# A change to a kernel

A Trainium2 kernel in raw Bass. Each change is traced through the code before it is run; then its result is given, and at the end why.

## The kernel

This version passes the check below.

~~~python
from contextlib import ExitStack
import numpy as np
import concourse.bass as bass
from concourse import mybir
F32 = mybir.dt.float32
F32R = mybir.dt.float32r
ALU = mybir.AluOpType
ACT = mybir.ActivationFunctionType
AX = mybir.AxisListType
P = 128
EPS = 1e-8
def rotation_terms():
    w, x, y, z = range(4)
    B = [[(w, 1), (x, 1), (y, 1), (z, 1)],
         [(x, -1), (w, 1), (z, -1), (y, 1)],
         [(y, -1), (z, 1), (w, 1), (x, -1)],
         [(z, -1), (y, -1), (x, 1), (w, 1)]]
    J = [[0, -1, -1, -1], [1, 0, -1, 1], [1, 1, 0, -1], [1, -1, 1, 0]]
    component = np.zeros((4, 4, 4), int)
    sign = np.zeros((4, 4, 4), np.float32)
    for o in range(4):
        for c in range(4):
            terms = [B[o][c]] + [(B[k][c][0], J[o][k] * B[k][c][1]) for k in range(4) if k != o]
            for t, (q, s) in enumerate(terms):
                component[o, c, t], sign[o, c, t] = q, s
    return component, sign
def adaln_ffn(nc, x, small, W1_first, W1_rest, W2, b2, out):
    n_batch, n_seq, C = x.shape
    F = W1_first.shape[2] + W1_rest.shape[2]
    LANES = C // 4
    BLOCK = 512
    N_BLOCKS = n_batch * n_seq // BLOCK
    LAST = N_BLOCKS - 1
    TT = BLOCK // P
    SQ = 32
    QUADS = P // SQ
    KC = C // P
    FT = F // P
    SLOTS = 4
    LAG = 2
    N_QUAT = 4 + 16 + 1
    NE = (small.shape[1] - KC * N_QUAT - 16 - FT) // KC
    WARM_UP = 7
    CHUNK = 2 * P
    N_CHUNKS = F // CHUNK
    W2_TILES = 2
    assert C == KC * P == CHUNK and KC == 2 and FT == 2 * N_CHUNKS and N_CHUNKS == 4
    x_blocks = x.rearrange("a (b p j) c -> (a b) p j c", p=P, j=TT)
    x_squares = x.rearrange("a (b t n) (q c) -> (a b) q t n c", t=SQ, n=QUADS * TT, q=QUADS)
    out_blocks = out.rearrange("a (b p j) c -> (a b) p j c", p=P, j=TT)
    with ExitStack() as ctx:
        def sb(name, shape, dt=F32):
            return ctx.enter_context(nc.sbuf_tensor(name, shape, dt))
        def sem(name):
            return ctx.enter_context(nc.semaphore(name))
        ident = sb("ident", [P, P])
        lane_eye = sb("lane_eye", [P, SQ])
        AT_SIGNS = KC * N_QUAT
        AT_ROUTER = AT_SIGNS + 16
        AT_B1 = AT_ROUTER + KC * NE
        quats = sb("quats", [P, AT_B1 + FT])
        lane_quats = quats[:, 0:AT_SIGNS].rearrange("p (k n) -> p k n", k=KC)
        left_terms = lane_quats[:, :, 0:4]
        right_terms = lane_quats[:, :, 4:20]
        gate = lane_quats[:, :, 20:21]
        signs = quats[:, AT_SIGNS:AT_ROUTER]
        wr_cols = quats[:, AT_ROUTER:AT_B1].rearrange("p (k e) -> p k e", k=KC)
        b1_cols = quats[:, AT_B1:]
        squares = sb("squares", [P, KC, 2 + 1 + 4 + 1])
        norms = sb("norms", [P, 2, KC])
        inv_norms = sb("inv_norms", [P, 2, KC])
        minus_half = sb("minus_half", [P, 2, KC])
        signed = sb("signed", [P, KC, 16])
        terms = sb("terms", [P, KC * 4, 4])
        M = sb("M", [P, KC, 4])
        gated = sb("gated", [P, KC, 4])
        R_raw = sb("R_raw", [P, KC * 4, SQ])
        inv_both = sb("inv_both", [P, KC])
        R = sb("R", [P, KC * 4, SQ])
        w1_raw = sb("w1_raw", [P, KC, F])
        b2_all = sb("b2_all", [P, C])
        w2 = sb("w2", [P, FT, C])
        w1_hi = sb("w1_hi", [P, KC, F], F32R)
        w1_lo = sb("w1_lo", [P, KC, F], F32R)
        wr_wide = sb("wr_wide", [P, KC, SQ])
        w2_parts = sb("w2_parts", [P, FT, 2, C], F32R)
        x_in = sb("x_in", [P, TT, C])
        x_sq = sb("x_sq", [P, QUADS * TT, LANES])
        xT = sb("xT", [P, KC, BLOCK])
        xT_hi = [sb(f"xT_hi{i}", [P, KC, BLOCK], F32R) for i in range(2)]
        xT_lo = [sb(f"xT_lo{i}", [P, KC, BLOCK], F32R) for i in range(2)]
        h_all = sb("h_all", [P, SLOTS, BLOCK])
        h_hi = sb("h_hi", [P, SLOTS, BLOCK], F32R)
        h_lo = sb("h_lo", [P, SLOTS, BLOCK], F32R)
        logits_wide = sb("logits_wide", [P, TT, SQ])
        logits = logits_wide[:, :, 0:NE]
        logit_max = sb("logit_max", [P, TT])
        shifted = sb("shifted", [P, TT, NE])
        e_const = sb("e_const", [P, 1])
        exps = sb("exps", [P, TT, NE])
        exp_sum = sb("exp_sum", [P, TT])
        inv_sum = sb("inv_sum", [P, TT])
        prob = sb("prob", [P, TT])
        rest = sb("rest", [P, TT, C])
        part = sb("part", [P, TT, C])
        y = sb("y", [P, TT, C])
        warm = sb("warm", [P, P])
        gelu_scratch = sb("gelu_scratch", [P, 1])
        acc = [ctx.enter_context(nc.psum_tensor(f"acc{j}", [P, 512], F32)) for j in range(TT)]
        acc_high = [bank[:, 0:C] for bank in acc]
        acc_low = [bank[:, C:2 * C] for bank in acc]
        pre = [ctx.enter_context(nc.psum_tensor(f"pre{i}", [P, 512], F32)) for i in range(2)]
        lT_bank = ctx.enter_context(nc.psum_tensor("lT_bank", [P, 512], F32))
        extra = ctx.enter_context(nc.psum_tensor("extra", [P, 512], F32))
        logitsT = lT_bank[:, 0:P].rearrange("p (j t) -> p j t", j=TT)
        HALF = BLOCK // 2
        xT_ps = [bank[:, :].rearrange("p (k t) -> p k t", k=KC) for bank in acc[2:]]
        wr_ps = extra[:, 0:KC * NE].rearrange("p (k e) -> p k e", k=KC)
        first_fold_banks = [bank[:, 0:CHUNK] for bank in acc[:KC]]
        fold_banks = [None] + [bank[:, :].rearrange("p (k f) -> p k f", k=KC) for bank in (lT_bank, extra, acc[3])]
        q_loaded = sem("q_loaded")
        first_x_loaded = [sem(f"first_x_loaded{i}") for i in range(2)]
        w1_loaded = [sem(f"w1_loaded{i}") for i in range(2)]
        w2_loaded = [sem(f"w2_loaded{i}") for i in range(FT // W2_TILES)]
        b2_loaded = sem("b2_loaded")
        x_loaded = sem("x_loaded")
        x_sq_loaded = sem("x_sq_loaded")
        stored = sem("stored")
        warm_zeroed = sem("warm_zeroed")
        zeroed = sem("zeroed")
        ident_ready = sem("ident_ready")
        consts_ready = sem("consts_ready")
        wr_padded = sem("wr_padded")
        step = sem("step")
        norms_ready = sem("norms_ready")
        inv_norms_ready = sem("inv_norms_ready")
        R_raw_ready = sem("R_raw_ready")
        R_ready = sem("R_ready")
        folded = sem("folded")
        wr_folded = sem("wr_folded")
        wr_ready = sem("wr_ready")
        xT_copied = sem("xT_copied")
        w1_first_hi_ready = sem("w1_first_hi_ready")
        w1_first_lo_ready = sem("w1_first_lo_ready")
        w1_hi_ready = sem("w1_hi_ready")
        w1_lo_ready = sem("w1_lo_ready")
        w2_hi_ready = sem("w2_hi_ready")
        w2_lo_ready = sem("w2_lo_ready")
        first_x_turned = sem("first_x_turned")
        x_turned = sem("x_turned")
        xT_hi_ready = sem("xT_hi_ready")
        xT_lo_ready = sem("xT_lo_ready")
        logitsT_done = sem("logitsT_done")
        logits_turned = sem("logits_turned")
        max_ready = sem("max_ready")
        shifted_ready = sem("shifted_ready")
        exps_ready = sem("exps_ready")
        sum_ready = sem("sum_ready")
        inv_sum_ready = sem("inv_sum_ready")
        prob_ready = sem("prob_ready")
        rest_ready = sem("rest_ready")
        pre_done = sem("pre_done")
        h_hi_ready = sem("h_hi_ready")
        h_ready = sem("h_ready")
        h_lo_ready = sem("h_lo_ready")
        acc_done = sem("acc_done")
        tile_done = sem("tile_done")
        part_ready = sem("part_ready")
        y_ready = sem("y_ready")
        block = ctx.enter_context(nc.Block())
        def chunk(i):
            return slice(i * CHUNK, (i + 1) * CHUNK)
        def store(engine, j):
            engine.wait_ge(y_ready, TT * LAST + j + 1)
            engine.dma_start(out_blocks[LAST, :, j, :], y[:, j, :]).then_inc(stored, 16)
        @block.sync
        def _(sp):
            sp.dma_start(w1_raw[:, :, chunk(0)], W1_first).then_inc(w1_loaded[0], 16)
            for i in range(2):
                tiles = slice(i * TT // 2, (i + 1) * TT // 2)
                sp.dma_start(x_in[:, tiles, :], x_blocks[0, :, tiles, :]).then_inc(first_x_loaded[i], 16)
            sp.dma_start(w1_raw[:, :, CHUNK:], W1_rest).then_inc(w1_loaded[1], 16)
            for i in range(FT // W2_TILES):
                tiles = slice(i * W2_TILES, (i + 1) * W2_TILES)
                sp.dma_start(w2[:, tiles, :], W2[i]).then_inc(w2_loaded[i], 16)
            def load_squares(b):
                for q in range(QUADS):
                    sp.dma_start(x_sq[q * SQ:(q + 1) * SQ, :, :], x_squares[b, q]).then_inc(x_sq_loaded, 16)
            load_squares(1)
            sp.dma_start(b2_all[:, :], b2.to_broadcast([P, C])).then_inc(b2_loaded, 16)
            for b in range(N_BLOCKS):
                if b > 0:
                    sp.wait_ge(y_ready, TT * b)
                    sp.dma_start(out_blocks[b - 1], y[:, :, :]).then_inc(stored, 16)
                if b + 2 < N_BLOCKS:
                    sp.wait_ge(x_turned, KC * (b + 1))
                    load_squares(b + 2)
                if b < LAST:
                    sp.wait_ge(rest_ready, TT * (b + 1))
                    sp.dma_start(x_in[:, :, :], x_blocks[b + 1]).then_inc(x_loaded, 16)
            for j in range(0, TT, 2):
                store(sp, j)
            sp.wait_ge(stored, 16 * (LAST + TT))
        @block.gpsimd
        def _(pool):
            nc.gpsimd.memset(ident[:, :], 0.0).then_inc(zeroed, 1)
            pool.wait_ge(zeroed, 1)
            nc.gpsimd.affine_select(out=ident[:, :], in_=ident[:, :], compare_op=ALU.not_equal, fill=1.0,
                                    base=0, pattern=[[-1, P]], channel_multiplier=1).then_inc(ident_ready, 1)
            nc.gpsimd.memset(minus_half[:, :, :], -0.5).then_inc(consts_ready, 1)
            nc.gpsimd.memset(e_const[:, :], float(np.e)).then_inc(consts_ready, 1)
            nc.gpsimd.memset(wr_wide[:, :, :], 0.0).then_inc(wr_padded, 1)
            pool.wait_ge(consts_ready, 2)
            pool.wait_ge(norms_ready, 2)
            nc.gpsimd.tensor_tensor(inv_norms[:, :, :], norms[:, :, :], minus_half[:, :, :],
                                    ALU.pow).then_inc(inv_norms_ready, 1)
            for b in range(N_BLOCKS):
                pool.wait_ge(max_ready, b + 1)
                nc.gpsimd.tensor_tensor(shifted[:, :, :], logits,
                                        logit_max[:, :].unsqueeze(2).to_broadcast([P, TT, NE]),
                                        ALU.subtract).then_inc(shifted_ready, 1)
                pool.wait_ge(shifted_ready, b + 1)
                nc.gpsimd.tensor_tensor(exps[:, :, :], e_const[:, :].unsqueeze(2).to_broadcast([P, TT, NE]),
                                        shifted[:, :, :], ALU.pow).then_inc(exps_ready, 1)
        @block.scalar
        def _(act):
            act.dma_start(quats[:, :], small).then_inc(q_loaded, 16)
            act.wait_ge(warm_zeroed, 1)
            nc.scalar.activation(gelu_scratch[:, :], warm[:, 0:1], ACT.Gelu)
            def split_x(b, k):
                act.wait_ge(x_turned, KC * (b - 1) + k + 1)
                nc.scalar.activation(xT_hi[b % 2][:, k, :], xT[:, k, :], ACT.Copy).then_inc(xT_hi_ready, 1)
            def split_first_x(half):
                act.wait_ge(first_x_turned, half + 1)
                nc.scalar.activation(xT_hi[0][:, :, half * HALF:(half + 1) * HALF], xT_ps[half],
                                     ACT.Copy).then_inc(xT_hi_ready, 1)
            def split_w1(i):
                act.wait_ge(folded, KC * (i + 1))
                nc.scalar.activation(w1_hi[:, :, chunk(i)], fold_banks[i], ACT.Copy).then_inc(w1_hi_ready, 1)
            def take_router():
                act.wait_ge(wr_folded, 1)
                act.wait_ge(wr_padded, 1)
                nc.scalar.activation(wr_wide[:, :, 0:NE], wr_ps, ACT.Copy).then_inc(wr_ready, 1)
            def copy_first_x(half):
                act.wait_ge(xT_lo_ready, half + 1)
                nc.scalar.activation(xT[:, :, half * HALF:(half + 1) * HALF], xT_ps[half],
                                     ACT.Copy).then_inc(xT_copied, 1)
            def gelu(b, f):
                act.wait_ge(pre_done, FT * b + f + 1)
                if f >= SLOTS:
                    act.wait_ge(acc_done, (FT - 1) * b + f + 1 - SLOTS)
                elif b > 0 and f == SLOTS - 1:
                    act.wait_ge(tile_done, TT * b)
                elif b > 0:
                    act.wait_ge(acc_done, (FT - 1) * (b - 1) + FT + f + 1 - SLOTS)
                s = f % SLOTS
                nc.scalar.activation(h_hi[:, s, :], pre[f % 2][:, :], ACT.Gelu,
                                     bias=b1_cols[:, f:f + 1]).then_inc(h_hi_ready, 1)
                if b == 0 and f == 0:
                    split_w1(1)
                nc.scalar.activation(h_all[:, s, :], pre[f % 2][:, :], ACT.Gelu,
                                     bias=b1_cols[:, f:f + 1]).then_inc(h_ready, 1)
            for half in range(2):
                split_first_x(half)
            take_router()
            for half in range(2):
                copy_first_x(half)
            for b in range(N_BLOCKS):
                for f in range(FT):
                    gelu(b, f)
                    if b == 0 and f == 0:
                        split_w1(2)
                        split_w1(3)
                    if f == 4 and b < LAST:
                        for k in range(KC):
                            split_x(b + 1, k)
            for j in range(1, TT, 2):
                store(act, j)
        @block.vector
        def _(dve):
            nc.vector.memset(warm[:, :], 0.0).then_inc(warm_zeroed, 1)
            nc.vector.memset(squares[:, :, :], EPS).then_inc(step, 1)
            dve.wait_ge(ident_ready, 1)
            nc.vector.tensor_reduce(lane_eye[:, :], ident[:, :].rearrange("p (o l) -> p l o", l=SQ),
                                    AX.X, ALU.add).then_inc(step, 1)
            dve.wait_ge(q_loaded, 16)
            dve.wait_ge(step, 2)
            nc.vector.tensor_tensor(squares[:, :, 0:2], left_terms[:, :, 0:2], left_terms[:, :, 0:2],
                                    ALU.mult).then_inc(step, 1)
            nc.vector.tensor_tensor(squares[:, :, 3:7], right_terms[:, :, ::4], right_terms[:, :, ::4],
                                    ALU.mult).then_inc(step, 1)
            nc.vector.tensor_tensor(signed[:, :, :], right_terms, signs.unsqueeze(1).to_broadcast([P, KC, 16]),
                                    ALU.mult).then_inc(step, 1)
            dve.wait_ge(step, 4)
            nc.vector.tensor_reduce(norms[:, 0, :], squares[:, :, 0:3], AX.X, ALU.add).then_inc(norms_ready, 1)
            nc.vector.tensor_reduce(norms[:, 1, :], squares[:, :, 3:8], AX.X, ALU.add).then_inc(norms_ready, 1)
            dve.wait_ge(step, 5)
            for k in range(KC):
                nc.vector.tensor_tensor(terms[:, 4 * k:4 * k + 4, :],
                                        signed[:, k, :].rearrange("p (c t) -> p c t", t=4),
                                        left_terms[:, k, :].unsqueeze(1).to_broadcast([P, 4, 4]),
                                        ALU.mult).then_inc(step, 1)
            dve.wait_ge(step, 7)
            nc.vector.tensor_reduce(M[:, :, :].rearrange("p k c -> p (k c)"), terms[:, :, :],
                                    AX.X, ALU.add).then_inc(step, 1)
            dve.wait_ge(step, 8)
            nc.vector.tensor_tensor(gated[:, :, :], M[:, :, :], gate.to_broadcast([P, KC, 4]),
                                    ALU.mult).then_inc(step, 1)
            dve.wait_ge(step, 9)
            nc.vector.tensor_tensor(R_raw[:, :, :], lane_eye[:, :].unsqueeze(1).to_broadcast([P, KC * 4, SQ]),
                                    gated[:, :, :].rearrange("p k c -> p (k c)").unsqueeze(2)
                                    .to_broadcast([P, KC * 4, SQ]), ALU.mult).then_inc(R_raw_ready, 1)
            dve.wait_ge(inv_norms_ready, 1)
            nc.vector.tensor_tensor(inv_both[:, :], inv_norms[:, 0, :], inv_norms[:, 1, :],
                                    ALU.mult).then_inc(step, 1)
            dve.wait_ge(R_raw_ready, 1)
            dve.wait_ge(step, 10)
            for k in range(KC):
                mine = slice(4 * k, 4 * k + 4)
                nc.vector.tensor_scalar(R[:, mine, :], R_raw[:, mine, :], inv_both[:, k:k + 1], None,
                                        ALU.mult).then_inc(R_ready, 1)
            def split_x(b, k):
                dve.wait_ge(xT_hi_ready, KC * b + k + 1)
                nc.vector.tensor_tensor(xT_lo[b % 2][:, k, :], xT[:, k, :],
                                        xT_hi[b % 2][:, k, :].bitcast(F32), ALU.subtract).then_inc(xT_lo_ready, 1)
            def split_first_x(half):
                tokens = slice(half * HALF, (half + 1) * HALF)
                dve.wait_ge(xT_hi_ready, half + 1)
                nc.vector.tensor_tensor(xT_lo[0][:, :, tokens], xT_ps[half], xT_hi[0][:, :, tokens].bitcast(F32),
                                        ALU.subtract).then_inc(xT_lo_ready, 1)
            def first_w1_high(k):
                dve.wait_ge(folded, k + 1)
                nc.vector.tensor_scalar(w1_hi[:, k, chunk(0)], first_fold_banks[k], inv_both[:, k:k + 1], None,
                                        ALU.mult).then_inc(w1_first_hi_ready, 1)
            def first_w1_low(k):
                dve.wait_ge(w1_first_hi_ready, k + 1)
                nc.vector.scalar_tensor_tensor(
                    out=w1_lo[:, k, chunk(0)], in0=first_fold_banks[k], scalar=inv_both[:, k:k + 1],
                    in1=w1_hi[:, k, chunk(0)].bitcast(F32), op0=ALU.mult,
                    op1=ALU.subtract).then_inc(w1_first_lo_ready, 1)
            def split_w1(i):
                dve.wait_ge(w1_hi_ready, i)
                nc.vector.tensor_tensor(w1_lo[:, :, chunk(i)], fold_banks[i], w1_hi[:, :, chunk(i)].bitcast(F32),
                                        ALU.subtract).then_inc(w1_lo_ready, 1)
            def split_w2(i):
                tiles = slice(i * W2_TILES, (i + 1) * W2_TILES)
                dve.wait_ge(w2_loaded[i], 16)
                nc.vector.tensor_copy(w2_parts[:, tiles, 0, :], w2[:, tiles, :]).then_inc(w2_hi_ready, 1)
                dve.wait_ge(w2_hi_ready, i + 1)
                nc.vector.tensor_tensor(w2_parts[:, tiles, 1, :], w2[:, tiles, :],
                                        w2_parts[:, tiles, 0, :].bitcast(F32), ALU.subtract).then_inc(w2_lo_ready, 1)
            def turn_x(b):
                dve.wait_ge(x_sq_loaded, 16 * QUADS * b)
                for k in range(KC):
                    nc.vector.transpose(xT[:, k, :].rearrange("p (j t s) -> p j s t", j=TT, s=QUADS),
                                        x_sq[:, :, k::KC].rearrange("p (s j) c -> p j s c", j=TT)
                                        ).then_inc(x_turned, 1)
            def low_hidden(b, f):
                s = f % SLOTS
                dve.wait_ge(h_ready, FT * b + f + 1)
                nc.vector.tensor_tensor(h_lo[:, s, :], h_all[:, s, :], h_hi[:, s, :].bitcast(F32),
                                        ALU.subtract).then_inc(h_lo_ready, 1)
            def logits_of(b):
                dve.wait_ge(logitsT_done, b + 1)
                for s in range(QUADS):
                    rows = slice(s * SQ, (s + 1) * SQ)
                    nc.vector.transpose(logits_wide[rows, :, :], logitsT[rows, :, :]).then_inc(logits_turned, 1)
                dve.wait_ge(logits_turned, QUADS * (b + 1))
                nc.vector.tensor_reduce(logit_max[:, :], logits, AX.X, ALU.max).then_inc(max_ready, 1)
            def probability(b):
                dve.wait_ge(exps_ready, b + 1)
                nc.vector.tensor_reduce(exp_sum[:, :], exps[:, :, :], AX.X, ALU.add).then_inc(sum_ready, 1)
                dve.wait_ge(sum_ready, b + 1)
                nc.vector.reciprocal(inv_sum[:, :], exp_sum[:, :]).then_inc(inv_sum_ready, 1)
                dve.wait_ge(inv_sum_ready, b + 1)
                nc.vector.tensor_tensor(prob[:, :], exps[:, :, NE - 1], inv_sum[:, :], ALU.mult).then_inc(prob_ready, 1)
                dve.wait_ge(prob_ready, b + 1)
            def bias_and_x(b, j):
                if b == 0:
                    dve.wait_ge(b2_loaded, 16)
                    dve.wait_ge(first_x_loaded[j * 2 // TT], 16)
                else:
                    dve.wait_ge(x_loaded, 16 * b)
                nc.vector.scalar_tensor_tensor(
                    out=rest[:, j, :], in0=b2_all[:, :], scalar=prob[:, j:j + 1], in1=x_in[:, j, :],
                    op0=ALU.mult, op1=ALU.add).then_inc(rest_ready, 1)
            def finish(b):
                if b > 0:
                    dve.wait_ge(stored, 16 * b)
                dve.wait_ge(rest_ready, TT * (b + 1))
                for j in range(TT):
                    dve.wait_ge(tile_done, TT * b + j + 1)
                    more = rest
                    if b < LAST:
                        nc.vector.scalar_tensor_tensor(
                            out=part[:, j, :], in0=acc_low[j], scalar=prob[:, j:j + 1], in1=rest[:, j, :],
                            op0=ALU.mult, op1=ALU.add).then_inc(part_ready, 1)
                        dve.wait_ge(part_ready, TT * b + j + 1)
                        more = part
                    nc.vector.scalar_tensor_tensor(
                        out=y[:, j, :], in0=acc_high[j], scalar=prob[:, j:j + 1], in1=more[:, j, :],
                        op0=ALU.mult, op1=ALU.add).then_inc(y_ready, 1)
            for k in range(KC):
                first_w1_high(k)
            for k in range(KC):
                first_w1_low(k)
            for half in range(2):
                split_first_x(half)
            split_w2(0)
            split_w1(1)
            for b in range(N_BLOCKS):
                if b > 0:
                    finish(b - 1)
                low_hidden(b, 0)
                if b == 0:
                    split_w1(2)
                    split_w1(3)
                    low_hidden(b, 1)
                    split_w2(1)
                    logits_of(b)
                else:
                    logits_of(b)
                    low_hidden(b, 1)
                low_hidden(b, 2)
                if b == 0:
                    split_w2(2)
                    low_hidden(b, 3)
                if b < LAST:
                    turn_x(b + 1)
                if b == 0:
                    split_w2(3)
                else:
                    low_hidden(b, 3)
                low_hidden(b, 4)
                if b < LAST:
                    for k in range(KC):
                        split_x(b + 1, k)
                probability(b)
                bias_and_x(b, 0)
                bias_and_x(b, 1)
                low_hidden(b, 5)
                bias_and_x(b, 2)
                bias_and_x(b, 3)
                low_hidden(b, 6)
                low_hidden(b, 7)
            finish(LAST)
        @block.tensor
        def _(pe):
            pe.wait_ge(warm_zeroed, 1)
            for _ in range(WARM_UP):
                nc.tensor.matmul(lT_bank[:, 0:P], warm[:, :], warm[:, :], start=True, stop=True)
            def fold(i):
                pe.wait_ge(w1_loaded[min(i, 1)], 16)
                if i == 2:
                    pe.wait_ge(wr_ready, 1)
                elif i == 3:
                    pe.wait_ge(xT_lo_ready, 2)
                    pe.wait_ge(xT_copied, 2)
                for k in range(KC):
                    nc.tensor.matmul(first_fold_banks[k] if i == 0 else fold_banks[i][:, k, :],
                                     (R_raw if i == 0 else R)[:, 4 * k:4 * k + 4, :], w1_raw[:, k, chunk(i)],
                                     start=True, stop=True).then_inc(folded, 1)
            def fold_router():
                pe.wait_ge(R_ready, KC)
                for k in range(KC):
                    last = nc.tensor.matmul(wr_ps[:, k, :], R[:, 4 * k:4 * k + 4, :], wr_cols[:, k, :],
                                            start=True, stop=True)
                last.then_inc(wr_folded, 1)
            def router(b):
                if b == 0:
                    pe.wait_ge(wr_ready, 1)
                    pe.wait_ge(xT_copied, 2)
                    pe.wait_ge(w1_lo_ready, 1)
                else:
                    pe.wait_ge(logits_turned, QUADS * b)
                    pe.wait_ge(x_turned, KC * b)
                tokens = xT[:, :, :].rearrange("p k (j s t) -> p k s j t", j=TT, s=QUADS)
                for k in range(KC):
                    for s in range(QUADS):
                        last = nc.tensor.matmul(lT_bank[s * SQ:(s + 1) * SQ, 0:P], wr_wide[:, k, :],
                                                tokens[:, k, s, :, :], start=(k == 0), stop=(k == KC - 1),
                                                tile_position=(0, s * SQ))
                last.then_inc(logitsT_done, 1)
            def opening():
                def products(w, part_of_x, half, f, ends=False):
                    tokens = slice(half * HALF, (half + 1) * HALF)
                    for k in range(KC):
                        last = nc.tensor.matmul(pre[f][:, tokens], w[:, k, f * P:(f + 1) * P], part_of_x[0][:, k, tokens],
                                                start=(w is w1_hi and part_of_x is xT_hi and half == 0 and k == 0),
                                                stop=(ends and k == KC - 1), skip_group_check=True)
                    return last
                pe.wait_ge(w1_first_hi_ready, KC)
                for half in range(2):
                    pe.wait_ge(xT_hi_ready, half + 1)
                    for f in range(2):
                        products(w1_hi, xT_hi, half, f)
                    if half == 0:
                        pe.wait_ge(w1_first_lo_ready, KC)
                    for f in range(2):
                        products(w1_lo, xT_hi, half, f)
                for f in range(2):
                    for half in range(2):
                        pe.wait_ge(xT_lo_ready, half + 1)
                        last = products(w1_hi, xT_lo, half, f, ends=True)
                    last.then_inc(pre_done, 1)
            def first_product(b, f):
                if b == 0 and f % 2 == 0:
                    pe.wait_ge(w1_lo_ready, f // 2)
                pe.wait_ge(h_ready, FT * b + f - 1)
                bank = pre[f % 2]
                cols = slice(f * P, (f + 1) * P)
                hi, lo = xT_hi[b % 2], xT_lo[b % 2]
                steps = [(w1_hi, hi, 0), (w1_hi, lo, 0), (w1_hi, hi, 1), (w1_hi, lo, 1), (w1_lo, hi, 0), (w1_lo, hi, 1)]
                for n, (w, part_of_x, k) in enumerate(steps):
                    last = nc.tensor.matmul(bank[:, :], w[:, k, cols], part_of_x[:, k, :],
                                            start=(n == 0), stop=(n == len(steps) - 1))
                last.then_inc(pre_done, 1)
            def high(b, f, j):
                rows = h_hi[:, f % SLOTS, j * P:(j + 1) * P]
                if b < LAST:
                    nc.tensor.matmul(acc[j][:, :], rows, w2_parts[:, f, :, :], start=(f == 0), stop=False)
                else:
                    nc.tensor.matmul(acc_high[j], rows, w2_parts[:, f, 0, :], start=(f == 0), stop=False)
                    nc.tensor.matmul(acc_high[j], rows, w2_parts[:, f, 1, :], start=False, stop=False)
            def low(b, f, j):
                return nc.tensor.matmul(acc_high[j], h_lo[:, f % SLOTS, j * P:(j + 1) * P], w2_parts[:, f, 0, :],
                                        start=False, stop=(f == FT - 1))
            def second_product(b, f):
                if b == 0 and f % W2_TILES == 0:
                    pe.wait_ge(w2_lo_ready, f // W2_TILES + 1)
                pe.wait_ge(h_hi_ready, FT * b + f + 1)
                if f == FT - 1:
                    pe.wait_ge(h_lo_ready, FT * b + f + 1)
                    for j in range(TT):
                        high(b, f, j)
                        low(b, f, j).then_inc(tile_done, 1)
                    return
                for j in range(TT):
                    if f == 0 and b == 0 and j == 3:
                        pe.wait_ge(w1_lo_ready, 3)
                    if f == 0 and b > 0:
                        pe.wait_ge(y_ready, TT * (b - 1) + j + 1)
                    high(b, f, j)
                pe.wait_ge(h_lo_ready, FT * b + f + 1)
                for j in range(TT):
                    last = low(b, f, j)
                last.then_inc(acc_done, 1)
            pe.wait_ge(R_raw_ready, 1)
            fold(0)
            pe.wait_ge(ident_ready, 1)
            channels = x_in[:, :, :].rearrange("p j (m k) -> p j k m", k=KC)
            for half in range(2):
                pe.wait_ge(first_x_loaded[half], 16)
                for k in range(KC):
                    for j in range(TT // 2):
                        last = nc.tensor.transpose(xT_ps[half][:, k, j * P:(j + 1) * P],
                                                   channels[:, half * TT // 2 + j, k], ident[:, :])
                last.then_inc(first_x_turned, 1)
            fold_router()
            opening()
            for i in range(1, N_CHUNKS):
                fold(i)
            for b in range(N_BLOCKS):
                for f in range(FT):
                    if b > 0 or f > 1:
                        first_product(b, f)
                    if b == 0 and f == LAG:
                        router(0)
                    if b > 0 and f == 0:
                        second_product(b - 1, FT - 1)
                    if f >= LAG:
                        second_product(b, f - LAG)
                second_product(b, FT - 2)
                if b < LAST:
                    router(b + 1)
            second_product(LAST, FT - 1)
def kernel(**inputs):
    import concourse.bacc as _bacc
    from concourse.bass_utils import run_bass_kernel_spmd as _run
    q_right = np.asarray(inputs["L0_cond_q_right"])
    n_quat, lanes = q_right.shape
    n_experts, hidden = inputs["L0_ffn_b1"].shape
    component, sign = rotation_terms()
    by_lane = [np.reshape(a, (-1, lanes // 2, 2)) for a in
               (inputs["cond_256"], q_right, inputs["L0_cond_spectral_gate"])]
    left, right, gate = [a.transpose(1, 2, 0) for a in by_lane]
    quat_rows = np.concatenate([np.concatenate(
        [left[:, :, [0, 1, 1, 1]], right[:, :, component[o].reshape(16)], gate], axis=2) for o in range(n_quat)])
    sign_rows = np.repeat(sign.reshape(n_quat, 16), lanes // 2, axis=0)
    router = np.reshape(np.transpose(inputs["L0_ffn_Wr"]), (P, -1))
    b1 = np.reshape(inputs["L0_ffn_b1"][n_experts - 1], (-1, P)).T
    W1 = np.reshape(inputs["L0_ffn_W1"][n_experts - 1], (P, 2, hidden))
    W2 = np.reshape(inputs["L0_ffn_W2"][n_experts - 1], (-1, 2, P, W1.shape[0] * 2)).transpose(0, 2, 1, 3)
    arrays = {
        "x": inputs["x"],
        "small": np.concatenate([quat_rows.reshape(P, -1), sign_rows, router, b1], axis=1),
        "W1_first": W1[:, :, :2 * P],
        "W1_rest": W1[:, :, 2 * P:],
        "W2": W2,
        "b2": inputs["L0_ffn_b2"][n_experts - 1:],
    }
    arrays = {name: np.ascontiguousarray(a) for name, a in arrays.items()}
    nc = _bacc.Bacc("TRN2", target_bir_lowering=False, num_devices=1)
    args = [nc.dram_tensor(f"in_{name}", a.shape, mybir.dt.from_np(a.dtype), kind="ExternalInput").ap()
            for name, a in arrays.items()]
    out = nc.dram_tensor("out", arrays["x"].shape, F32, kind="ExternalOutput").ap()
    adaln_ffn(nc, *args, out)
    r = _run(nc, [{f"in_{name}": a for name, a in arrays.items()}], core_ids=[0])
    return r.results[0]["out"]
~~~

## The check

Each version is built for the chip and then run in the instruction-level simulator with its race detector on. The run must end, and the outputs must be finite and agree with the reference within bounds. A version can fail by a data race, a semaphore race, a deadlock, NaN or inf, wrong values, a read of memory that it has not written, or a refusal by the build. The simulator fills memory that was never written with NaN and refuses most reads of bytes that still belong to an earlier tile. The race detector takes semaphore waits and drains, with what follows from them, as order. Queue order serves between TensorE's matmuls and transposes, except in the row-tile case below; on another engine it does not order a compute instruction's write after an earlier compute instruction's read, whatever the distance. It also counts as data races, when nothing orders them, two engines on one PSUM bank and 32-partition quadrant, reads included; two matmuls from different row tiles of one tiling mode into one bank and quadrant; and two Pool instructions in which different Q7 cores both read or both write the same 16 partitions, the cores being counted from each operand's start partition. A wait on an engine's compute instruction covers its earlier compute instructions. Most reads of SBUF or PSUM bytes last written under another tensor's name are refused, padding included.

## Change 1, to the kernel above

~~~diff
--- before.py
+++ after.py
@@ -38,6 +38,7 @@
     FT = F // P
     SLOTS = 4
     LAG = 2
+    SINGLE = 5
     N_QUAT = 4 + 16 + 1
     NE = (small.shape[1] - KC * N_QUAT - 16 - FT) // KC
     WARM_UP = 7
@@ -384,22 +385,34 @@
                 nc.vector.scalar_tensor_tensor(
                     out=rest[:, j, :], in0=b2_all[:, :], scalar=prob[:, j:j + 1], in1=x_in[:, j, :],
                     op0=ALU.mult, op1=ALU.add).then_inc(rest_ready, 1)
+            def add_low(b, j):
+                nc.vector.scalar_tensor_tensor(
+                    out=part[:, j, :], in0=acc_low[j], scalar=prob[:, j:j + 1], in1=rest[:, j, :],
+                    op0=ALU.mult, op1=ALU.add).then_inc(part_ready, 1)
+            def add_high(j):
+                nc.vector.scalar_tensor_tensor(
+                    out=y[:, j, :], in0=acc_high[j], scalar=prob[:, j:j + 1], in1=part[:, j, :],
+                    op0=ALU.mult, op1=ALU.add).then_inc(y_ready, 1)
             def finish(b):
                 if b > 0:
                     dve.wait_ge(stored, 16 * b)
                 dve.wait_ge(rest_ready, TT * (b + 1))
                 for j in range(TT):
                     dve.wait_ge(tile_done, TT * b + j + 1)
-                    more = rest
-                    if b < LAST:
-                        nc.vector.scalar_tensor_tensor(
-                            out=part[:, j, :], in0=acc_low[j], scalar=prob[:, j:j + 1], in1=rest[:, j, :],
-                            op0=ALU.mult, op1=ALU.add).then_inc(part_ready, 1)
-                        dve.wait_ge(part_ready, TT * b + j + 1)
-                        more = part
-                    nc.vector.scalar_tensor_tensor(
-                        out=y[:, j, :], in0=acc_high[j], scalar=prob[:, j:j + 1], in1=more[:, j, :],
-                        op0=ALU.mult, op1=ALU.add).then_inc(y_ready, 1)
+                    add_low(b, j)
+                    dve.wait_ge(part_ready, TT * b + j + 1)
+                    add_high(j)
+            def last_lows():
+                dve.wait_ge(acc_done, (FT - 1) * LAST + SINGLE)
+                dve.wait_ge(rest_ready, TT * N_BLOCKS)
+                for j in range(TT):
+                    add_low(LAST, j)
+            def finish_last():
+                dve.wait_ge(stored, 16 * LAST)
+                dve.wait_ge(part_ready, TT * N_BLOCKS)
+                for j in range(TT):
+                    dve.wait_ge(tile_done, TT * LAST + j + 1)
+                    add_high(j)
             for k in range(KC):
                 first_w1_high(k)
             for k in range(KC):
@@ -441,9 +454,11 @@
                 low_hidden(b, 5)
                 bias_and_x(b, 2)
                 bias_and_x(b, 3)
+                if b == LAST:
+                    last_lows()
                 low_hidden(b, 6)
                 low_hidden(b, 7)
-            finish(LAST)
+            finish_last()
         @block.tensor
         def _(pe):
             pe.wait_ge(warm_zeroed, 1)
@@ -517,14 +532,17 @@
                 last.then_inc(pre_done, 1)
             def high(b, f, j):
                 rows = h_hi[:, f % SLOTS, j * P:(j + 1) * P]
-                if b < LAST:
+                if b < LAST or f < SINGLE:
                     nc.tensor.matmul(acc[j][:, :], rows, w2_parts[:, f, :, :], start=(f == 0), stop=False)
                 else:
-                    nc.tensor.matmul(acc_high[j], rows, w2_parts[:, f, 0, :], start=(f == 0), stop=False)
-                    nc.tensor.matmul(acc_high[j], rows, w2_parts[:, f, 1, :], start=False, stop=False)
+                    nc.tensor.matmul(acc_high[j], rows, w2_parts[:, f, 0, :], start=False, stop=False,
+                                     skip_group_check=True)
+                    nc.tensor.matmul(acc_high[j], rows, w2_parts[:, f, 1, :], start=False, stop=False,
+                                     skip_group_check=True)
             def low(b, f, j):
                 return nc.tensor.matmul(acc_high[j], h_lo[:, f % SLOTS, j * P:(j + 1) * P], w2_parts[:, f, 0, :],
-                                        start=False, stop=(f == FT - 1))
+                                        start=False, stop=(f == FT - 1 or (b == LAST and f == SINGLE - 1)),
+                                        skip_group_check=(b == LAST and f >= SINGLE))
             def second_product(b, f):
                 if b == 0 and f % W2_TILES == 0:
                     pe.wait_ge(w2_lo_ready, f // W2_TILES + 1)
@@ -540,11 +558,27 @@
                         pe.wait_ge(w1_lo_ready, 3)
                     if f == 0 and b > 0:
                         pe.wait_ge(y_ready, TT * (b - 1) + j + 1)
+                    if b == LAST and f == SINGLE:
+                        pe.wait_ge(part_ready, TT * LAST + j + 1)
                     high(b, f, j)
                 pe.wait_ge(h_lo_ready, FT * b + f + 1)
                 for j in range(TT):
                     last = low(b, f, j)
                 last.then_inc(acc_done, 1)
+            def last_two():
+                f = FT - 1
+                pe.wait_ge(h_lo_ready, FT * LAST + f)
+                for j in range(TT - 1):
+                    high(LAST, f - 1, j)
+                    low(LAST, f - 1, j)
+                pe.wait_ge(h_lo_ready, FT * LAST + f + 1)
+                high(LAST, f, 0)
+                low(LAST, f, 0).then_inc(tile_done, 1)
+                high(LAST, f - 1, TT - 1)
+                low(LAST, f - 1, TT - 1)
+                for j in range(1, TT):
+                    high(LAST, f, j)
+                    low(LAST, f, j).then_inc(tile_done, 1)
             pe.wait_ge(R_raw_ready, 1)
             fold(0)
             pe.wait_ge(ident_ready, 1)
@@ -568,12 +602,16 @@
                         router(0)
                     if b > 0 and f == 0:
                         second_product(b - 1, FT - 1)
-                    if f >= LAG:
+                    if f >= LAG and (b < LAST or f < SINGLE):
                         second_product(b, f - LAG)
-                second_product(b, FT - 2)
+                    elif b == LAST and f == SINGLE:
+                        for g in range(f - LAG, SINGLE):
+                            second_product(b, g)
                 if b < LAST:
+                    second_product(b, FT - 2)
                     router(b + 1)
-            second_product(LAST, FT - 1)
+            second_product(LAST, SINGLE)
+            last_two()
 def kernel(**inputs):
     import concourse.bacc as _bacc
     from concourse.bass_utils import run_bass_kernel_spmd as _run
~~~

### Trace

1. Hunks in order.
- `SINGLE = 5`: new constant.
- DVE: `add_low`, `add_high` factored out; `finish(b)` always does both; new `last_lows` (reads `acc_low[j]`, `rest`, `prob`; writes `part`; waits `acc_done`, `rest_ready`; increments `part_ready`); new `finish_last` (waits `stored`, `part_ready`, `tile_done`; writes `y`).
- DVE loop: `last_lows()` after `bias_and_x(b, 3)` when b == LAST; `finish_last()` replaces `finish(LAST)`.
- PE `high`: in LAST, f < 5 writes the whole bank `acc[j][:, :]`; f >= 5 writes `acc_high[j]` twice with `start=False` and `skip_group_check=True`.
- PE `low`: `stop` also at LAST, f = 4; `skip_group_check` at LAST, f >= 5.
- `second_product`: a wait on `part_ready` at LAST, f = 5.
- New `last_two`: f = 6 and 7 of LAST, increments `tile_done` only.
- PE main loop: new order of second products in LAST.

2. Constants: C = 256, TT = 4, FT = 8, SLOTS = 4, LAG = 2. The input shapes are not printed; `load_squares(1)` is unconditional, so LAST = L >= 1. No new buffers, banks or semaphores.

3. PE order in block L (fp = `first_product`, sp = `second_product`). f=0: fp0, sp(L-1,7). f=1: fp1. f=2: fp2, sp0. f=3: fp3, sp1. f=4: fp4, sp2. f=5: fp5, then `range(3, 5)` gives sp3, sp4. f=6: fp6. f=7: fp7. Then sp5 and `last_two` with f=6 and 7. In `last_two`, f=6 covers j=0,1,2, later j=3; f=7 covers j=0, later 1..3. Every (f, j) pair appears once. Blocks b < L keep the old order, including sp(b,6) and `router(b + 1)`.

4. `acc_done` counts. Each earlier block gives 7 (f = 0..6; f = 7 returns early with `tile_done`). In L, sp0..sp5 give 7L+1..7L+6. `last_two` gives none, so 7L+7 never arrives. Does anything wait for it? `gelu(L, f)` for f >= 4 waits `(FT - 1) * b + f + 1 - SLOTS` = 7L+f-3, at most 7L+4 for f=7. `last_lows` waits 7L+5, which is sp4's last `low`. All are reachable. `tile_done` gets 4 increments in j order 0,1,2,3, matching `TT * LAST + j + 1`.

5. Is there a cycle between ACT and PE? fp(f) waits `h_ready >= 8L+f-1`, that is gelu(f-2). fp6 needs gelu4, which needs fp4 and `acc_done` 7L+1 (sp0): issued earlier. fp7 needs gelu5: fp5 and sp1. gelu6 needs fp6 and sp2; gelu7 needs fp7 and sp3 (7L+4). sp3 and sp4 need `h_hi_ready`, `h_lo_ready` of f=3,4, from gelu3, gelu4 and `low_hidden(L,3)`, `low_hidden(L,4)`; none of these depends on a PE instruction later than fp4 or sp0. No cycle.

6. A cycle between DVE and PE? DVE order in L: low4, `probability`, bias 0,1, low5, bias 2,3, `last_lows`, low6, low7, `finish_last`. `low_hidden(L,5)` needs gelu5, available after fp5 and sp1. `last_lows` needs sp4, which needs only low4, earlier on DVE. sp5 waits `part_ready >= 4L+j+1`: `finish(0..L-1)` gave 4L, `last_lows` adds 4 more, and it does not depend on sp5. `h_lo_ready` 8L+6 is low5, already done. `last_two` waits 8L+7 (low6) and 8L+8 (low7); these need gelu6, gelu7, hence fp6, fp7, issued before sp5. The chain runs to the end.

7. The new PSUM read in the middle of accumulation. `add_low(LAST, j)` reads `acc_low[j]`, the same bank and all four quadrants that PE writes. The Trainium skill, "PSUM — Partial Sum Buffer", says two engines on one bank and quadrant collide even at disjoint columns, so guards must cover the bank. Before the read: `dve.wait_ge(acc_done, (FT - 1) * LAST + SINGLE)` is met by the last matmul of sp4, attached to the matmul itself; matmuls complete in program order and the wait covers earlier ones, so all writes to acc[0..3] through f=4 are done. During the read: PE can run fp6, fp7, which write `pre[0]`, `pre[1]` only, or sp5 on tiles that DVE has already read, in other banks. After the read: the next write to acc[j] is `high(L,5,j)`, behind `pe.wait_ge(part_ready, TT * LAST + j + 1)`. The `low(L,5,j)` loop follows all four waits. Both sides are closed.

8. `finish_last` reading `acc_high[j]` while `last_two` continues. `tile_done` 4L+1 comes from `low(LAST, 7, 0)`. Bank 0 received f=6 earlier and nothing afterwards; the following matmuls go to bank 3 (f=6), then banks 1,2,3 (f=7). For j=3, f=6 precedes f=7 in PE queue order. Each bank's last write carries its increment, so DVE and PE are on different banks.

9. h slots. `last_two` has no `h_hi_ready` wait. Is `h_hi[:, 2]` (f=6) ordered? `h_lo_ready` 8L+7 is `low_hidden(L,6)`, which waited `h_ready` 8L+7, the second activation of gelu6; that covers the earlier `h_hi` write on ACT. The same holds for f=7, slot 3. Overwrites: gelu6 takes slot 2 after sp2, gelu7 slot 3 after sp3; low6 and low7 follow those through `h_ready`. Slots 0 and 1 (f=4,5) are not rewritten, so the later position of sp5 is safe.

10. SBUF on DVE. `add_low` reads `rest` after `rest_ready >= 4(L+1)`, and `prob` after the `prob_ready` wait in `probability`. It overwrites `part[:, j]`, last read by `add_high` in `finish(L-1)`; queue order alone does not order that. The wait on `prob_ready` L+1 is on a later DVE instruction and covers those reads. `add_high` reads `part` after `part_ready >= TT * N_BLOCKS`, and writes `y` after `stored >= 16 * LAST`, the wait the old `finish(LAST)` had. At that time only the L block stores have been issued, since the last stores wait on `y_ready`. One PSUM tensor input per instruction, as permitted.

11. Values and written-bits. sp0 in L writes all 512 columns with `start=True`: bits cleared, then set on both halves. No later `start` hits the bank. The same page says `last_mm` has no observable effect, bits stay set, DVE accesses leave them alone, and a synchronised read mid-group is allowed. So after `stop=True` at f=4, the `start=False` matmuls of f=5..7 add to `acc_high`. `acc_low` holds h_hi·w2_lo for f=0..4; `acc_high` holds h_hi·w2_hi and h_lo·w2_hi for all f, plus h_hi·w2_lo for f=5..7. y = prob·acc_high + prob·acc_low + rest contains every term once.

12. Group flags. Every matmul after the f=4 stop (`high` else-branch, `low` with f >= 5) carries `skip_group_check=True`. Up to f=4 the pattern is whole-bank start, half-bank `low`, stop on `low`, so the group is closed before DVE reads. The group check itself is not printed.

13. Weighing. Counts are reachable, no cycle was found, the sums are complete. The riskiest new access is `add_low(LAST, j)` reading `acc_low[j]` between PE writes to that bank; it is closed by the `acc_done` wait at 7L+5 before it and `pe.wait_ge(part_ready, TT * LAST + j + 1)` after it. The version is expected to pass.

Verdict before the run: it passes the check (chance of passing: 88 in 100).

### Result

The version passed the check. It also gave the right result on a Trainium2 chip.

## Why change 1 passed

A near version failed with a data race:

~~~text
PsumBankConflict: PSUM bank conflict (core 0): DVE READ(acc3) and the earlier PE WRITE(acc3) both use PSUM bank 3, partitions 0-31, and nothing orders them: the earlier instruction is PE instruction #532 and engine DVE is only synchronized with PE instructions through #529.
Prior Instruction I-1275 :  PE Matmult out=[dt.float32@acc3_set+128:[[512, 128], [1, 128]]] in=[dt.float32r@w2_parts_set+3712:[[4096, 128], [1, 128]], dt.float32r@h_lo_set+1920:[[2048, 128], [1, 128]]] start_tensor_calc=False stop_tensor_calc=True tile_size=(128, 128) tile_position=(0, 0)  update:S[tile_done]++1
[cut]
~~~

From that version to this one (the hunks that bear on the fault; 3 others are left out):

~~~diff
--- before.py
+++ after.py
@@ -391,7 +390,7 @@
                     out=part[:, j, :], in0=acc_low[j], scalar=prob[:, j:j + 1], in1=rest[:, j, :],
                     op0=ALU.mult, op1=ALU.add).then_inc(part_ready, 1)
-            def add_high(j, cols=slice(0, C)):
+            def add_high(j):
                 nc.vector.scalar_tensor_tensor(
-                    out=y[:, j, cols], in0=acc_high[j][:, cols], scalar=prob[:, j:j + 1], in1=part[:, j, cols],
+                    out=y[:, j, :], in0=acc_high[j], scalar=prob[:, j:j + 1], in1=part[:, j, :],
                     op0=ALU.mult, op1=ALU.add).then_inc(y_ready, 1)
             def finish(b):
@@ -412,10 +411,7 @@
                 dve.wait_ge(stored, 16 * LAST)
                 dve.wait_ge(part_ready, TT * N_BLOCKS)
-                for j in range(TT - 1):
+                for j in range(TT):
                     dve.wait_ge(tile_done, TT * LAST + j + 1)
                     add_high(j)
-                for half in range(2):
-                    dve.wait_ge(tile_done, TT * LAST + TT + half)
-                    add_high(TT - 1, slice(half * C // 2, (half + 1) * C // 2))
             for k in range(KC):
                 first_w1_high(k)
@@ -548,15 +544,4 @@
                                         start=False, stop=(f == FT - 1 or (b == LAST and f == SINGLE - 1)),
                                         skip_group_check=(b == LAST and f >= SINGLE))
-            def last_half(half):
-                f, j = FT - 1, TT - 1
-                cols = slice(half * C // 2, (half + 1) * C // 2)
-                hi = h_hi[:, f % SLOTS, j * P:(j + 1) * P]
-                lo = h_lo[:, f % SLOTS, j * P:(j + 1) * P]
-                nc.tensor.matmul(acc[j][:, cols], hi, w2_parts[:, f, 0, cols], start=False, stop=False,
-                                 skip_group_check=True)
-                nc.tensor.matmul(acc[j][:, cols], hi, w2_parts[:, f, 1, cols], start=False, stop=False,
-                                 skip_group_check=True)
-                nc.tensor.matmul(acc[j][:, cols], lo, w2_parts[:, f, 0, cols], start=False, stop=True,
-                                 skip_group_check=True).then_inc(tile_done, 1)
             def second_product(b, f):
                 if b == 0 and f % W2_TILES == 0:
@@ -592,9 +577,7 @@
                 high(LAST, f - 1, TT - 1)
                 low(LAST, f - 1, TT - 1)
-                for j in range(1, TT - 1):
+                for j in range(1, TT):
                     high(LAST, f, j)
                     low(LAST, f, j).then_inc(tile_done, 1)
-                for half in range(2):
-                    last_half(half)
             pe.wait_ge(R_raw_ready, 1)
             fold(0)
~~~

The riskiest places are the DVE reads of the `acc` banks while PE is still working on the last block. The deciding rule comes from the Trainium skill, "PSUM — Partial Sum Buffer": two engines on one bank and quadrant collide even at disjoint columns. The message applies the same rule.

In `finish_last`, `dve.wait_ge(tile_done, TT * LAST + j + 1)` is met by `low(LAST, f, j).then_inc(tile_done, 1)`, the last write to `acc[j]`. The earlier read in `add_low` sits between the `acc_done` wait and `pe.wait_ge(part_ready, TT * LAST + j + 1)`.

The near version split tile 3 into two `last_half` calls of three matmuls each, with one `tile_done` increment per half. The message names I-1275, a 128-column write at `acc3_set+128`. Its operands are `h_lo_set+1920` (3·512 + 3·128) and `w2_parts_set+3712` (7·512 + 128), which makes it the last matmul of `last_half(1)`, PE #532. DVE was synchronized only through #529, three earlier, the end of `last_half(0)`. The DVE side is cut from the message. It is likely the first-half `add_high`, reading columns 0 to 127 of bank 3 while PE writes columns 128 to 255. The near version on a chip is not run; that page reports a collision error and wrong reads for such overlaps.

The trace in hindsight. Step 8 decided it: "Each bank's last write carries its increment", and that DVE waits for that increment before it reads the bank in `finish_last` is the property that the near version lost on bank 3. Step 7 supplied the bank rule and closed both sides of `add_low`. Step 13 ranked that read as the riskiest access, while the near version broke at the read covered by step 8. Step 12 rested on an unprinted group check, and step 2 on unprinted shapes. The pass settles that the check accepts the `skip_group_check` pattern. The chip result bears out step 11, accumulation continuing after `stop=True` at f = 4.

To carry over. When a change lets VectorE read a PSUM accumulator earlier to shorten the tail, check that the awaited increment sits on the last matmul into that bank and quadrant, or that the next matmul there waits for the read. Splitting the bank by columns does not separate the two engines.
